# A change to a kernel

A Trainium2 kernel in raw Bass. Each change is traced through the code before it is run; then its result is given, and at the end why.

## The inputs

From the reference program:

~~~python
kernel_name = 'mk_conv_seq_d2_conv_nchw512_r2_c64233'
~~~

The reference program's inputs, by name, type and shape:

~~~text
x: float32 [8, 256, 48, 48]
L0_conv_Wk: float32 [256, 256]
L0_conv_bk: float32 [256]
L0_conv_Wq: float32 [256, 256]
L0_conv_bq: float32 [256]
L0_conv_Wv: float32 [256, 256]
L0_conv_bv: float32 [256]
L0_conv_Wp: float32 [256, 256]
L0_conv_bp: float32 [256]
L1_conv_w_qkv: float32 [768, 256]
L1_conv_w_dw: float32 [768, 1, 5, 5]
L1_conv_w_pw: float32 [96, 8, 8]
L1_conv_w_proj: float32 [256, 512]
L1_conv_bn_gamma: float32 [256]
L1_conv_bn_beta: float32 [256]
~~~

## The kernel

This version passes the check below. Parts that the changes do not touch are left out, as marked.

~~~python
from contextlib import ExitStack
import concourse.bass as bass
from concourse import mybir
from concourse.alu_op_type import AluOpType as ALU
ACT = mybir.ActivationFunctionType
F32 = mybir.dt.float32
F32R = mybir.dt.float32r
AX = mybir.AxisListType
P = 128
NIMG, C, H, W = 8, 256, 48, 48
HW = H * W
CT = C // P
CHUNK = 8 * W
NCH = HW // CHUNK
HEADS0, HD0 = 8, 32
PAIR = 2 * P
NPAIR = HW // PAIR
DIM, SCALE5 = 8, 5
NU = 6
# ... lines 20 to 22 left out
NG = 8
PY, PX = H // 2, W // 4
PLANE = PY * PX
ROW = PX + 1
PADDED = (PY + 1) * ROW
COLUMNS = (2, 3, 0, 1)
NB = 16
# ... lines 30 to 34 left out
XPART = HW // 4
DT, AG = -(-NG * PADDED // P), HW // (2 * P)
DG = -(-DT // 2)
QPAD = DT * P
REST = 2 * QPAD + 3 * HALF + 2 * HW + HB * PLANE + 2 * (P + 1) - 4 * CT * HW
PRODUCTS = ((0, 0, 0), (0, 1, 0), (2, 0, 1), (2, 1, 1))
SEG = (0, None, DG, 2 * DG)
NTR = 2 * DG
SPIN = HW // 2
SPINS = [[lane // 16 * 16 + 2 * k + lane % 2 for lane in range(32)] for k in range(DIM)]
def slot_of(product):
    _, source, half = PRODUCTS[product]
    return 2 * source + half
def wait_count(eng, sem, value):
    if isinstance(value, int) and value <= 0:
        return
    eng.wait_ge(sem, value)
def settle(eng, value):
    return value if isinstance(value, int) else eng.snap(value)
def image_of(array, i):
    return array[i] if isinstance(i, int) else array[bass.ds(i, 1)].rearrange("o p c t -> p (o c) t")
def cut(array, *shapes):
    pieces, first = [], 0
    for shape in shapes:
        size = 1
        for n in shape:
            size *= n
        names = "abc"[:len(shape)]
        pieces.append(array[:, first:first + size].rearrange(
# ... lines 64 to 70 stand in the diff
        def ps(name, shape):
            return ctx.enter_context(nc.psum_tensor(name, shape, F32))
        xs = sb("xs", [P, 2, CT, HW])
        xhi = sb("xhi", [P, 2, CT, HW], F32R)
        xlo = sb("xlo", [P, 2, CT, HW], F32R)
        wkqv = sb("wkqv", [P, CT, 3 * C])
        whi = sb("whi", [P, CT, 3 * C], F32R)
        wlo = sb("wlo", [P, CT, 3 * C], F32R)
        wp = sb("wp", [P, CT, C])
        bqv = sb("bqv", [P, 2, C])
        bkp = sb("bkp", [P, 2, CT])
        ident = sb("ident0", [P, P])
        mask32 = sb("mask32", [P, P])
        keys = sb("keys", [P, CT, HW])
        nmax = sb("nmax", [P, CT])
        ksum = sb("ksum", [P, CT])
        rk = sb("rk", [P, CT])
        vT = sb("vT", [P, HW // P, C])
        ekT = sb("ekT", [P, 2, 2, C])
        ctxm = sb("ctxm", [P, CT, P])
        qs = sb("qs", [P, NPAIR, 2, HEADS0, HD0])
        qmx = sb("qmx", [P, 2, 2 * HEADS0])
        qsm = sb("qsm", [P, 2, 2 * HEADS0])
        qrc = sb("qrc", [P, 2, 2 * HEADS0])
        mthi = sb("mthi", [P, CT, C], F32R)
        mtlo = sb("mtlo", [P, CT, C], F32R)
        qnhi = sb("qnhi", [P, 2, CT, PAIR], F32R)
        qnlo = sb("qnlo", [P, 2, CT, PAIR], F32R)
        kx = ps("kx", [P, 2, 512])
        qv = ps("qv", [P, 4, 512])
        ep = ps("ep", [P, 2, 512])
        def ebank(n):
# ... lines 103 to 116 stand in the diff
        PIECES = 4
        PIECE = HW // PIECES
        x_first = [sem(f"l0_x_first{s}") for s in range(PIECES)]
        def piece(array, par, s):
            return array[:, par, :, s * PIECE:(s + 1) * PIECE]
        def split_input(eng, par, it):
            eng.wait_ge(x_in[1 - par], (it + 1) * 16)
            return 1 - par
        block = ctx.enter_context(nc.Block())
        @block.sync
        def _(sp):
            sp.dma_start(wkqv[:], dram["wkqv"]).then_inc(wkqv_in, 16)
            for s in range(PIECES):
                sp.dma_start(piece(xs, 0, s), dram["x"][0][:, :, s * PIECE:(s + 1) * PIECE]).then_inc(x_first[s], 16)
# ... lines 131 to 136 stand in the diff
                    stored = settle(sp, (it + 1) * 16)
                    here = settle(sp, 2 * it + par)
                    there = settle(sp, 2 * it + par + 2)
                    sp.wait_ge(x1_done, written)
                    sp.dma_start(image_of(dram["x1"], here),
# ... lines 142 to 153 stand in the diff
            pe.wait_ge(w_lo, 1)
            def product3(out, left, right, start, stop):
                (lhi, llo), (rhi, rlo) = left, right
                nc.tensor.matmul(out, lhi, rhi, start=start, stop=False, skip_group_check=True)
                nc.tensor.matmul(out, lhi, rlo, start=False, stop=False, skip_group_check=True)
                return nc.tensor.matmul(out, llo, rhi, start=False, stop=stop, skip_group_check=True)
            def image(n, par):
                def x_part(kc, first, size):
                    return tuple(x[:, par, kc, first:first + size] for x in (xhi, xlo))
                def w_part(kc, first, size):
                    return tuple(w[:, kc, first:first + size] for w in (whi, wlo))
                def key_group(g):
                    m, c = g // NCH, g % NCH
                    if n == 0 and m == 0:
                        pieces = -(-(c + 1) * CHUNK // PIECE)
                        pe.wait_ge(hi_ready, pieces)
                        pe.wait_ge(lo_ready, pieces)
                    if g < 2:
                        wait_count(pe, x1_done, n * NPAIR - 1 + g)
                    else:
                        pe.wait_ge(k_freed, n * NK + g - 1)
                    for kc in range(CT):
                        mm = product3(kx[:, (g + 1) % 2, :CHUNK], w_part(kc, m * P, P), x_part(kc, c * CHUNK, CHUNK),
                                      kc == 0, kc == CT - 1)
                    mm.then_inc(k_filled, 1)
                def token_major(g):
# ... lines 180 to 183 left out
                    for t in range(2):
                        for kc in range(CT):
                            mm = product3(qv[:, 2 * (g % 2) + t, :], x_part(kc, (2 * g + t) * P, P),
                                          w_part(kc, C, 2 * C), kc == 0, kc == CT - 1)
                    mm.then_inc(qv_filled, 1)
                def turn_keys(g):
                    if g == 0:
                        pe.wait_ge(exp_done, (n + 1) * CT)
# ... lines 192 to 199 left out
                def context(g):
                    pe.wait_ge(e_freed, n * NE + g + 1)
                    pe.wait_ge(v_done, n * NPAIR + g + 1)
                    if g == 0:
                        pe.wait_ge(k_freed, (n + 1) * NK)
# ... lines 205 to 238 left out
                if n:
                    pe.wait_ge(hi_ready, (n + 1) * PIECES)
                    pe.wait_ge(lo_ready, (n + 1) * PIECES)
                for g in range(NK):
                    key_group(g)
                if n == 0:
                    pe.wait_ge(w_in, 16 * NW)
# ... lines 246 to 267 left out
            for it in range(1, NIMG // 2):
# ... lines 269 to 271 left out
        def _(act):
            act.wait_ge(wkqv_in, 16)
            nc.scalar.copy(whi[:], wkqv[:]).then_inc(w_hi, 1)
            def high(par, s):
                nc.scalar.copy(piece(xhi, par, s), piece(xs, par, s)).then_inc(hi_ready, 1)
# ... lines 277 to 279 left out
            act.wait_ge(w_in, 16 * NW)
            def image(n, par, it, nxt):
                def exponentials(g):
                    act.wait_ge(e_filled, n * NE + g + 1)
                    wait_count(act, ctx_step, n * NPAIR + g - 1)
                    nc.scalar.copy(ekT[:, g % 2], ebank(g)).then_inc(e_freed, 1)
# ... lines 286 to 289 left out
                for g in range(NK):
                    m, c = g // NCH, g % NCH
                    act.wait_ge(k_filled, n * NK + g + 1)
                    nc.scalar.activation(keys[:, m, c * CHUNK:(c + 1) * CHUNK], kx[:, (g + 1) % 2, :CHUNK],
                                         ACT.Identity, bias=bkp[:, 0, m:m + 1]).then_inc(k_freed, 1)
                wait_count(act, rk_ready, n)
                for m in range(CT):
                    act.wait_ge(nmax_ready, n * CT + m + 1)
                    nc.scalar.activation(keys[:, m, :], keys[:, m, :], ACT.Exp, bias=nmax[:, m:m + 1],
                                         accum_out=ksum[:, m:m + 1]).then_inc(exp_done, 1)
                for g in range(NPAIR):
# ... lines 301 to 303 left out
                    if nxt and 3 <= g < 3 + PIECES:
                        if g == 3:
                            wait_count(act, qv_filled, n * NPAIR)
# ... lines 307 to 309 left out
                def queries(g):
                    act.wait_ge(e_filled, n * NE + NPAIR + g + 1)
                    wait_count(act, x_filled, n * NPAIR + (g - 1 if g >= 2 else 0))
                    nc.scalar.copy(qnhi[:, g % 2], ebank(NPAIR + g)).then_inc(e_freed, 1)
# ... lines 314 to 326 left out
            for it in range(1, NIMG // 2 - 1):
                for par in range(2):
                    image(2 * it + par, par, it, True)
            for par in range(2):
                image(NIMG - 2 + par, par, NIMG // 2 - 1, par == 0)
        @block.gpsimd
        def _(pool):
            def low(n, par, s):
                pool.wait_ge(hi_ready, n * PIECES + s + 1)
                nc.gpsimd.tensor_tensor(piece(xlo, par, s), piece(xs, par, s), piece(xhi, par, s).bitcast(F32),
                                        ALU.subtract).then_inc(lo_ready, 1)
# ... lines 338 to 348 left out
            for it in range(1, NIMG // 2 - 1):
                for par in range(2):
                    image(2 * it + par, par, True)
            for par in range(2):
                image(NIMG - 2 + par, par, par == 0)
        @block.vector
        def _(dve):
            dve.wait_ge(w_hi, 1)
            nc.vector.tensor_tensor(wlo[:], wkqv[:], whi[:].bitcast(F32), ALU.subtract).then_inc(w_lo, 1)
            for s in range(PIECES):
                dve.wait_ge(hi_ready, s + 1)
                nc.vector.tensor_tensor(piece(xlo, 0, s), piece(xs, 0, s), piece(xhi, 0, s).bitcast(F32),
                                        ALU.subtract).then_inc(lo_ready, 1)
            dve.wait_ge(w_in, 16 * NW)
            def image(n, par):
                def values(g):
                    dve.wait_ge(qv_filled, n * NPAIR + g + 1)
# ... lines 366 to 369 left out
                def shift_q(g):
# ... lines 371 to 379 left out
                    nc.vector.tensor_tensor(qh, qh, qmx[:, g % 2].rearrange("p (h o) -> p h o", o=1).to_broadcast(
                        [P, 2 * HEADS0, HD0]), ALU.subtract).then_inc(q_shifted, 1)
# ... lines 382 to 388 left out
                def low_q(g):
                    dve.wait_ge(e_freed, n * NE + NPAIR + g + 1)
                    wait_count(dve, x_filled, n * NPAIR + (g - 1 if g >= 2 else 0))
                    nc.vector.tensor_tensor(qnlo[:, g % 2], ebank(NPAIR + g), qnhi[:, g % 2].bitcast(F32),
                                            ALU.subtract).then_inc(qnlo_ready, 1)
# ... lines 394 to 401 left out
                wait_count(dve, exp_done, n * CT)
                for m in range(CT):
                    dve.wait_ge(k_freed, n * NK + (m + 1) * NCH)
                    nc.vector.tensor_reduce(nmax[:, m:m + 1], keys[:, m, :], AX.X, ALU.max,
                                            negate=True).then_inc(nmax_ready, 1)
# ... lines 407 to 412 left out
                dve.wait_ge(exp_done, (n + 1) * CT)
# ... lines 414 to 416 left out
                dve.wait_ge(ctx_step, (n + 1) * NPAIR)
                nc.vector.tensor_tensor(ctxm[:], kx[:, 0, 0:CT * P].rearrange("p (h k) -> p h k", h=CT),
                                        mask32[:].rearrange("p (o k) -> p o k", o=1).to_broadcast([P, CT, P]),
                                        ALU.mult).then_inc(ctx_masked, 1)
                low_q(0)
                low_q(1)
                dve.wait_ge(rk_ready, n + 1)
                for h in range(CT):
                    dve.wait_ge(mthi_ready, n * CT + h + 1)
                    nc.vector.scalar_tensor_tensor(out=mtlo[:, h], in0=mbank(h), scalar=rk[:, h:h + 1],
                                                   in1=mthi[:, h].bitcast(F32), op0=ALU.mult, op1=ALU.subtract
                                                   ).then_inc(mtlo_ready, 1)
                for g in range(NPAIR):
                    if 1 <= g < NPAIR - 1:
                        low_q(g + 1)
                    add_x(g)
            for par in range(2):
                image(par, par)
# ... lines 435 to 441 stand in the diff
        def ps(name, shape):
            return ctx.enter_context(nc.psum_tensor(name, shape, F32))
        whi = sb("w1hi", [P, CT, NU, P], F32R)
        wlo = sb("w1lo", [P, CT, NU, P], F32R)
        wproj = sb("wproj", [P, 4, C])
        taps = sb("taps", [P, 2, NB, DIM + KROWS * NG])
        wc = sb("wc", [P, NB, KROWS, DIM, NG])
        ident = sb("ident1", [P, P])
        mask8 = sb("mask8", [P, 2, P])
        headsel = sb("headsel", [P, 2, 2, 32])
# ... lines 452 to 458 stand in the diff
        dsel = sb("dsel", [P, 4, 2, 32])
        mt = sb("mt1", [P, 4, C])
        rhi = sb("rhi", [P, 2, CHUNK], F32R)
        rlo = sb("rlo", [P, 2, CHUNK], F32R)
        spun = sb("spun", [P, 2, SPIN])
        sums = sb("sums", [P, 2, DIM])
        vkd = sb("vkd", [P, 2, DIM + 1])
        pj = ps("pj", [P, 2, 512])
        cv = ps("cv", [P, 2, 512])
# ... lines 468 to 486 stand in the diff
        NDEN = NCH // 2
        NLAY = 16
        Y_CHUNKS = {1: (0, 1), 2: (2, 3), 3: (4, 5)}
        SPREADS = {(0, 5): range(0, 2), (0, 6): range(2, 5), (0, 7): range(5, 8),
                   **{(1, j): range(8 + 2 * j, 10 + 2 * j) for j in range(NG)}}
        spread_raw = stage.rearrange("p h j n -> p (h j n)")[:, 0:8 * P].rearrange("p (c j h) -> p c j h", c=2, j=4)
        def inner(b, plane):
            first = plane * PADDED + ROW
            return qpad[:, b, first:first + WINDOW].rearrange("p (r c) -> p r c", c=ROW)[
                :, :, (0 if plane % 4 >= 2 else 1):(PX if plane % 4 >= 2 else PX + 1)]
        def ring(n, h):
            return (2 * n + h) % 3
        def ring_at(n, h):
            return ((2 * n + h) // 3 + 1) * 16
        def x_part(array, s):
            return array[:, :, s * XPART:(s + 1) * XPART]
        def laid_at(i, u):
            return (NU // 2 * i + u // 2 + 1) * NLAY
        def tiles_of(p, g):
            return range(min(2, DT - 2 * g) if PRODUCTS[p][1] == 0 else 2)
        def raw_slot(p):
            return 1 if p == 2 else 0
        def groups_of(p):
            return DG if PRODUCTS[p][1] == 0 else AG
        def bc_bank(i, k):
            return (cv if i is last_image and k % 4 >= 2 else tr)[:, k % 2]
        def y_bank(k):
            return (cv if k % 4 < 2 else tr)[:, k % 2]
        def shares(groups, first, last):
            return [range(groups * max(0, min(c, last) - first) // (last - first),
                          groups * max(0, min(c + 1, last) - first) // (last - first)) for c in range(NG)]
        def unit_at(i, u):
            return (i, u) if u < NU else (i + 1, u - NU)
# ... lines 520 to 529 stand in the diff
            def replicate(i, u):
                n = i * NU + u
                sp.wait_ge(pj_freed, (n + 1) * NG)
                if n >= 2:
                    for h in range(2):
                        sp.wait_ge(rep_in[ring(n - 2, h)], ring_at(n - 2, h))
                sp.dma_start(dram["padded"][u % 2].rearrange("l p n -> p l n"),
                             qpad[:, u % 2, 0:NG * PADDED].rearrange("p (l n) -> p l n", l=NG)
                             ).then_inc(padded_out[u % 2], 16)
                replica(i, u, 0)
            def replica(i, u, h):
                n = i * NU + u
                size = HB * PADDED + ROW - 1 if h == 0 else HB * PADDED - 1
                sp.wait_ge(padded_out[u % 2], (n // 2 + 1) * 16)
                if 2 * n + h >= 3:
                    sp.wait_ge(cv_filled, (n - 1) * NG + (4 if h else 0))
                rows = dram["padded"][u % 2]
                sp.dma_start(rep[:, ring(n, h), 0:size], bass.AP(
                    rows.tensor, rows.offset + h * HB * PADDED, [[NB * PADDED, P // 2], [1, 2], [1, size]])).then_inc(rep_in[ring(n, h)], 16)
            def lay_store(i, u, halves=range(2)):
                for h in halves:
                    sp.wait_ge(cv_freed, i * (NU * NG) + u * NG + 4 * (h + 1))
                    wait_count(sp, lay_done[u % 2][h], laid_at(i, u - 2))
                    sp.dma_start(dram["phases"][u % 2, 4 * h:4 * h + 4].rearrange("j p n -> p j n"), stage[:, h]
                                 ).then_inc(lay_stored[u % 2][h], 16)
            def lay_load(i, u):
                part, half = PARTS[u], HALVES[u]
                dst = kva[:, part - 1] if part else q[:, 2 + half]
# ... lines 558 to 563 stand in the diff
                    sp.wait_ge(lay_stored[u % 2][h], laid_at(i, u))
                    sp.dma_start(dst[h:P:2], dram["phases"][u % 2, 4 * h:4 * h + 4].rearrange(
                        "j (k o) n -> (j k) (o n)", o=NG)).then_inc(lay_done[u % 2][h], 16)
            def image(i, nxt):
                for u in range(NU):
                    if u + 2 < NU or nxt:
                        ahead, v = unit_at(i, u + 2)
                        sp.wait_ge(wc_ready, 2 * (i * NU + u) + 2)
                        sp.dma_start(taps[:, v % 2], dram["taps"][v]).then_inc(taps_in[v % 2], 16)
                    lay_store(i, u, [0])
                    if u + 1 < NU or nxt:
                        replica(*unit_at(i, u + 1), 1)
                    lay_store(i, u, [1])
                    if u == 3:
                        lay_load(i, 2)
                    if u != 2:
                        lay_load(i, u)
                    if u == 3:
                        sp.wait_ge(pj_filled, i * (NU * NG) + NU * NG)
                        sp.dma_start(x1[:], dram["x1"][i + 1 if nxt else i]).then_inc(x_in if nxt else x_again, 16)
# ... lines 584 to 588 left out
            def store_y(at, chunks):
                span = slice(chunks[0] * CHUNK, (chunks[-1] + 1) * CHUNK)
                sp.dma_start(image_of(dram["y"], at)[:, :, span], q[:, 2:4, span]).then_inc(y_out, 16)
            replicate(0, 0)
            replica(0, 0, 1)
            replicate(0, 1)
            for i in range(NIMG):
                image(i, i + 1 < NIMG)
            sp.wait_ge(y_out, 16 * len(Y_CHUNKS) * (NIMG - 1))
            sp.wait_ge(cv_filled, NIMG * NU * NG)
            for u in (NU - 2, NU - 1):
                for h in range(2):
                    sp.wait_ge(lay_done[u % 2][h], laid_at(NIMG - 1, u))
            sp.wait_ge(tr_filled, NIMG * NTR + AG)
            sp.wait_ge(vkd_ready, 2 * NIMG - 1)
            sp.wait_ge(dsel_ready, 4 * NIMG)
            sp.wait_ge(q_copied, 2 * NIMG)
            for n, (y, x, loaded) in enumerate(early):
                sp.dma_start(y, dram["y"][n]).then_inc(loaded, 16)
                if x is not None:
# ... lines 609 to 616 stand in the diff
                        pe.wait_ge(xlo_ready, 4 * i + c // 2 + 1)
                    g = i * (NU * NG) + u * NG + c
                    wait_count(pe, pj_freed, g - 1)
                    for kc in range(CT):
                        high, low = (a[:, kc, c * PLANE:(c + 1) * PLANE] for a in (xhi[:], xlo[:]))
                        nc.tensor.matmul(pj[:, c % 2, :PLANE], whi[:, kc, u, :], high, start=(kc == 0), stop=False)
                        nc.tensor.matmul(pj[:, c % 2, :PLANE], whi[:, kc, u, :], low, start=False, stop=False)
                        mm = nc.tensor.matmul(pj[:, c % 2, :PLANE], wlo[:, kc, u, :], high, start=False, stop=(kc == CT - 1))
                    mm.then_inc(pj_filled, 1)
            def convolve(i, u, j):
                if j == 0:
                    pe.wait_ge(rep_in[ring(i * NU + u, 0)], ring_at(i * NU + u, 0))
                if j == 4:
                    pe.wait_ge(rep_in[ring(i * NU + u, 1)], ring_at(i * NU + u, 1))
                if j % 4 == 0:
                    pe.wait_ge(wc_ready, 2 * (i * NU + u) + j // 4 + 1)
                wait_count(pe, cv_freed, i * (NU * NG) + u * NG + j - 1)
                if 2 <= u <= 4 and j == 0:
                    wait_count(pe, y_freed, 2 * NCH * i - (10, 6, 2)[u - 2])
                for dy in range(KROWS):
                    for b in range(2):
                        first = (2 * (j % 4) + b) * PADDED + dy * ROW
                        window = rep[:, ring(i * NU + u, j // 4), first:first + WINDOW].rearrange("p (r c) -> p r c", c=ROW)[:, :, 0:PX]
# ... lines 640 to 643 left out
            def product(i, p, groups):
                u, source, _ = PRODUCTS[p]
                base = i * NTR + SEG[p]
                last = groups_of(p) - 1
                def step(g):
                    pe.wait_ge(tr_freed, base + g + 1)
                    if g == 0:
                        wait_count(pe, vk_freed, 2 * i + (p + 1) // 2)
                        pe.wait_ge(ones_set, 1)
# ... lines 653 to 656 left out
                for g in groups:
                    if g == 0 and source == 0:
                        pe.wait_ge(pj_freed, i * (NU * NG) + (u + 2) * NG)
# ... lines 660 to 666 left out
                    for t in tiles_of(p, g):
                        for kv in range(2):
                            first = (2 * g + t) * P
                            src = (kva if source else qpad)[:, kv, first:first + P]
# ... lines 671 to 720 left out
            def output(i, chunks, u):
# ... lines 722 to 725 left out
                for c in chunks:
                    for m in range(CT):
                        k = 2 * c + m
                        if c >= chunks[0] + 2:
# ... lines 730 to 772 left out
                        turn_product(i, 0)
                    if u == 3:
                        project_product(i, 0)
            project(0, 0)
            project(0, 1)
            pe.wait_ge(w_in, 16 * NW)
            pe.wait_ge(spread_ready, 1)
            image(0, False, True)
            for i in range(1, NIMG - 1):
                image(i, True, True)
            image(NIMG - 1, True, False)
            turn_product(last_image, 3)
            project_product(last_image, 3)
            denominators(last_image, 0)
            denominators(last_image, 1)
            spread_out(last_image, range(8))
            denominators(last_image, 2)
            spread_out(last_image, range(8, 4 * NCH))
            output(last_image, range(NCH), None)
# ... lines 792 to 803 stand in the diff
                    act.wait_ge(padded_out[u % 2], (NU // 2 * i + u // 2) * 16)
                    if u in (0, 1):
                        act.wait_ge(tr_filled, i * NTR)
                    if u in (2, 3):
                        act.wait_ge(tr_filled, i * NTR + DG)
                    if u in (4, 5):
                        act.wait_ge(tr_filled, (i + 1) * NTR)
                    if u == 0 or u == 1:
                        wait_count(act, q_copied, 2 * (i - 1) + u + 1)
                for c in chunks:
                    act.wait_ge(pj_filled, i * (NU * NG) + u * NG + c + 1)
                    nc.scalar.copy(inner(u % 2, c), pj[:, c % 2, :PLANE].rearrange("p (r c) -> p r c", c=PX)
                                   ).then_inc(pj_freed, 1)
# ... lines 817 to 822 stand in the diff
                    op = nc.scalar.activation(
                        q[:, HALVES[u], l * PLANE:(l + 2) * PLANE].rearrange("p (l r c) -> p l r c", l=2, r=PY),
                        pair.rearrange("p l (r c) -> p l r c", c=ROW)[:, :, :, 0:PX], ACT.Relu)
                op.then_inc(q_copied, 1)
            def convolve(i, u, j):
                if j % 4 == 0:
                    wait_count(act, lay_stored[(u - 1) % 2][j // 4], laid_at(i, u - 1))
                act.wait_ge(cv_filled, i * (NU * NG) + u * NG + j + 1)
                nc.scalar.activation(stage[:, j // 4, j % 4], cv[:, j % 2, :PLANE], ACT.Copy if PARTS[u] == 2 else ACT.Relu
                                     ).then_inc(cv_freed, 1)
            def product(i, p, groups):
                base = i * NTR + SEG[p]
                for g in groups:
                    act.wait_ge(tr_filled, base + g + 1)
                    wait_count(act, vk_step, base + (g - 1 if g >= 2 else 0))
                    bank = tr[:, g % 2, :].rearrange("p (x t c) -> p x t c", x=2, t=2)
                    n = len(tiles_of(p, g))
                    if PRODUCTS[p][1] == 0:
                        nc.scalar.activation(kvT[:, g % 2, 0, 0:n, 0:P], bank[:, 0, 0:n], ACT.Relu)
                        nc.scalar.copy(kvT[:, g % 2, 1, 0:n, 0:P], bank[:, 1, 0:n]).then_inc(tr_freed, 1)
                    else:
                        nc.scalar.copy(kvT[:, g % 2, :, :, 0:P], bank).then_inc(tr_freed, 1)
                    if g == groups_of(p) - 1:
                        act.wait_ge(vk_step, base + groups_of(p))
                        wait_count(act, dsel_ready, 4 * i + 1 if p == 3 else 4 * (i - 1) + p + 1)
                        nc.scalar.copy(vkraw[:, raw_slot(p), :], vk[:, 0:P + 1]).then_inc(vk_freed, 1)
            def round_reciprocals(i, d):
                act.wait_ge(r_ready, i * NDEN + d + 1)
                wait_count(act, bc_filled, 4 * NCH * i + (8 if d == 2 else 0))
                nc.scalar.copy(rhi[:, d % 2, :], rcp[:, (d % 2) * CHUNK:(d % 2 + 1) * CHUNK]).then_inc(rhi_ready, 1)
            def turn_product(i, p):
                act.wait_ge(sa_filled, 4 * i + p + 1)
                nc.scalar.copy(vkmT[:, p % 2, :], ao[:, 0:P]).then_inc(sa_freed, 1)
            def project_product(i, p):
# ... lines 857 to 859 left out
                nc.scalar.copy(mt[:, slot_of(p), :], ao[:, P:P + C]).then_inc(sb_freed, 1)
            def output(i, chunks):
                for c in chunks:
                    for m in range(CT):
                        act.wait_ge(y_filled, 2 * NCH * i + 2 * c + 2)
                        nc.scalar.copy(q[:, 2 + m, c * CHUNK:(c + 1) * CHUNK], y_bank(2 * c + m)[:, :CHUNK]
# ... lines 866 to 910 left out
            act.wait_ge(w_in, 16 * NW)
            nc.scalar.copy(spread[:], spread_raw).then_inc(spread_ready, 1)
            image(0, False, True)
            for i in range(1, NIMG - 1):
                image(i, True, True)
            image(NIMG - 1, True, False)
# ... lines 917 to 922 left out
        def _(pool):
            nc.gpsimd.memset(rep[:, :, HB * PADDED:], 0.0)
            nc.gpsimd.memset(qpad[:], 0.0).then_inc(zeroed, 1)
            nc.gpsimd.memset(kvT[:, :, 1, :, P:P + 1], 1.0).then_inc(ones_set, 1)
            pool.wait_ge(w_in, 16 * NW)
# ... lines 928 to 944 left out
            def weights(i, u, halves=range(2)):
                for h in halves:
# ... lines 947 to 956 left out
                    op.then_inc(wc_ready, 1)
            def attend(i, ds):
                for d in ds:
                    pool.wait_ge(rhi_ready, i * NDEN + d + 1)
                    wait_count(pool, bc_filled, 4 * NCH * i + (8 if d == 2 else 0))
                    nc.gpsimd.tensor_tensor(rlo[:, d % 2, :], rcp[:, (d % 2) * CHUNK:(d % 2 + 1) * CHUNK],
                                            rhi[:, d % 2, :].bitcast(F32), ALU.subtract).then_inc(rlo_ready, 1)
            weights(0, 0)
            for i in range(NIMG):
                if i:
                    masked(i - 1, 3)
                weights(i, 1, [0])
                if i:
                    attend(i - 1, [0])
                weights(i, 1, [1])
                if i:
                    attend(i - 1, [1, 2])
                weights(i, 2)
                masked(i, 0)
                weights(i, 3)
                masked(i, 1)
                weights(i, 4)
                masked(i, 2)
                weights(i, 5)
                if i != last_image:
                    weights(i + 1, 0)
            masked(last_image, 3)
            attend(last_image, range(NDEN))
# ... lines 985 to 997 stand in the diff
                if share[0] == 0:
                    for u in (PRODUCTS[p][0], PRODUCTS[p][0] + 1):
                        for h in range(2):
                            dve.wait_ge(lay_done[u % 2][h], laid_at(i, u))
                def turn(t):
                    piece = slice(t // DIM * SPIN, (t // DIM + 1) * SPIN)
                    wait_count(dve, spun_summed, first + t - 1)
                    nc.vector.stream_shuffle(spun[:, t % 2], vc[:, piece], SPINS[t % DIM]).then_inc(spun_ready, 1)
                def add(t):
                    piece = slice(t // DIM * SPIN, (t // DIM + 1) * SPIN)
                    out = (sums[:, 0] if t < DIM else sums[:, 1])[:, t % DIM:t % DIM + 1]
                    dve.wait_ge(spun_ready, first + t + 1)
                    nc.vector.scalar_tensor_tensor(out=spun[:, t % 2], in0=kc[:, piece], scalar=1.0, in1=spun[:, t % 2],
                                                   op0=ALU.mult, op1=ALU.mult, accum_out=out).then_inc(spun_summed, 1)
                for t in share:
                    if t == 0:
                        turn(0)
                    if t + 1 < 16:
                        turn(t + 1)
                    add(t)
                if share[-1] == 15:
                    wait_count(dve, dsel_ready, 4 * (i - 1) + p + 1)
                    nc.vector.tensor_reduce(vkd[:, p // 2, DIM:DIM + 1], kc, AX.X, ALU.add)
                    dve.wait_ge(spun_summed, first + 16)
# ... lines 1022 to 1035 left out
            def statistics(i, chunks):
                for c in chunks:
# ... lines 1038 to 1040 left out
            def bnst_at(i, m, c):
                if isinstance(i, int):
                    return bnst[:, m, i, c, :]
                return bnst[:, m, bass.ds(i, 1), c, :].rearrange("p o s -> p (o s)")
# ... lines 1045 to 1065 left out
            for i in range(1, NIMG):
# ... lines 1067 to 1073 left out
def phase_out(nc, dram, sem, bnst, q, x1, early, x_again):
    with ExitStack() as ctx:
        def sb(name, shape):
            return ctx.enter_context(nc.sbuf_tensor(name, shape, F32))
        xb = sb("xb", [P, 2, CT, HW])
# ... lines 1079 to 1086 left out
        g_in, stat, root, load0, load4, scaled, summed, store0, store1, store2, store3, store4 = (
            sem(f"out_{n}") for n in
            "g_in stat root load0 load4 scaled summed store0 store1 store2 store3 store4".split())
        y_third, _, load3 = early[2]
        buffers = ((q[:, 2:4, :], x1[:], load0), *early[:2], (y_third, xb[:, 0], load3), (q[:, 0:2, :], xb[:, 1], load4))
        store = (store0, store1, store2, store3, store4)
        NB = len(buffers)
        order = (NIMG - 1, *range(NIMG - 1))
        block = ctx.enter_context(nc.Block())
        @block.sync
        def _(sp):
            sp.dma_start(gb[:], dram["gb"]).then_inc(g_in, 16)
            for k in range(len(early), NIMG):
# ... lines 1100 to 1102 left out
                if k > len(early):
                    sp.dma_start(y, dram["y"][order[k]]).then_inc(loaded, 16)
                sp.dma_start(x, dram["x1"][order[k]]).then_inc(loaded, 16)
        @block.scalar
        def _(act):
            def store_out(k):
                act.wait_ge(summed, k + 1)
                act.dma_start(dram["out"][order[k]], buffers[k % NB][0]).then_inc(store[k % NB], 16)
# ... lines 1111 to 1113 left out
            for k in range(NIMG):
                y, _, loaded = buffers[k % NB]
# ... lines 1116 to 1122 left out
            store_out(NIMG - 1)
            for r in range(NB):
                act.wait_ge(store[r], 16 * len(range(r, NIMG, NB)))
        @block.vector
        def _(dve):
# ... lines 1128 to 1132 left out
            for m in range(CT):
                step(nc.vector.bn_aggr(agg[:, m], bnst[:, m].rearrange("p i c s -> p (i c s)")))
            step(nc.vector.tensor_scalar(ve[:], agg[:, :, 1], EPS_BN, None, ALU.add))
            dve.wait_ge(root, 1)
            dve.wait_ge(g_in, 16)
            step(nc.vector.reciprocal(r0[:], rt[:]))
            step(nc.vector.tensor_tensor(t0[:], r0[:], r0[:], ALU.mult))
            step(nc.vector.tensor_tensor(t0[:], t0[:], ve[:], ALU.mult))
            step(nc.vector.tensor_scalar(t0[:], t0[:], -0.5, 1.5, ALU.mult, ALU.add))
            step(nc.vector.tensor_tensor(r0[:], r0[:], t0[:], ALU.mult))
            step(nc.vector.tensor_tensor(sc[:], r0[:], gb[:, 0], ALU.mult))
            step(nc.vector.tensor_tensor(t0[:], agg[:, :, 0], sc[:], ALU.mult))
            nc.vector.tensor_tensor(sh[:], gb[:, 1], t0[:], ALU.subtract).then_inc(stat, 1)
            for k in range(NIMG):
                y, x, _ = buffers[k % NB]
                dve.wait_ge(scaled, k + 1)
                if k == 0:
                    dve.wait_ge(x_again, 16)
                nc.vector.tensor_tensor(y, y, x, ALU.add).then_inc(summed, 1)
def build(nc, dram):
    with ExitStack() as ctx:
# ... lines 1154 to 1160 stand in the diff
        y_third = nc.alloc_sbuf_tensor_at("y_third", [P, CT, HW], F32, offset=nc.sbuf_base)
        xhi = ctx.enter_context(nc.sbuf_tensor("x1hi", [P, CT, HW], F32R))
        work = ctx.enter_context(nc.sbuf_tensor("work", [P, 4 * CT * HW + REST + 2 * CHUNK], F32))
        x_again = sem("out_x_again")
# ... lines 1165 to 1171 stand in the diff
    a = {n: np.ascontiguousarray(v) for n, v in inputs.items()}
    def columns(v, parts):
        return v.reshape(parts, P).T
    out = {}
    x = a["x"].reshape(NIMG, CT, P, PY, 2, PX, 4)[..., list(COLUMNS)]
    out["x"] = x.transpose(0, 2, 1, 4, 6, 3, 5).reshape(NIMG, P, CT, HW)
    wkqv = np.concatenate([a["L0_conv_Wk"].T, a["L0_conv_Wq"].T, a["L0_conv_Wv"].T], 1)
    out["wkqv"] = wkqv.reshape(CT, P, 3 * C).transpose(1, 0, 2)
    out["wp"] = a["L0_conv_Wp"].T.reshape(CT, P, C).transpose(1, 0, 2)
    out["bqv"] = np.broadcast_to(np.stack([a["L0_conv_bq"], a["L0_conv_bv"]]), (P, 2, C))
    out["bkp"] = np.stack([columns(a["L0_conv_bk"], CT), columns(a["L0_conv_bp"], CT)], 1)
    rows = np.array([[3 * DIM * h + DIM * PARTS[u] + d for h in range(16 * HALVES[u], 16 * HALVES[u] + 16)
                      for d in range(DIM)] for u in range(NU)])
    by_dim = rows.reshape(NU, NB, DIM).transpose(0, 2, 1).reshape(NU, P)
    wq = a["L1_conv_w_qkv"][by_dim]
    out["wqkv"] = wq.transpose(2, 0, 1).reshape(CT, P, NU, P).transpose(1, 0, 2, 3)
    pw = a["L1_conv_w_pw"][rows[:, ::DIM] // DIM]
    pwe = np.broadcast_to(pw.transpose(3, 0, 1, 2)[:, None], (NG, DIM, 2, NU, NB, DIM)).reshape(P, NU, NB, DIM)
    dw = a["L1_conv_w_dw"].reshape(-1, SCALE5, SCALE5)[rows].reshape(NU, NB, DIM, SCALE5, SCALE5)
# ... lines 1191 to 1216 left out
def kernel(**inputs):
# ... lines 1218 to 1221 left out
    arrays, dram = {}, {}
    for name, a in layouts(inputs).items():
        arrays[f"in_{name}"] = a
        dram[name] = nc.dram_tensor(f"in_{name}", a.shape, mybir.dt.from_np(a.dtype), kind="ExternalInput").ap()
    for name in ("x1", "y"):
        dram[name] = nc.dram_tensor(f"scratch_{name}", (NIMG, P, CT, HW), F32).ap()
    dram["padded"] = nc.dram_tensor("scratch_padded", (2, NG, P, PADDED), F32).ap()
    dram["phases"] = nc.dram_tensor("scratch_phases", (2, NG, P, PLANE), F32).ap()
    dram["out"] = nc.dram_tensor("out_0", (NIMG, P, CT, HW), F32, kind="ExternalOutput").ap()
    build(nc, dram)
    r = _run(nc, [arrays], core_ids=[0])
    got = r.results[0]["out_0"]
    got = got.reshape(NIMG, P, CT, 2, 4, PY, PX)[:, :, :, :, [COLUMNS.index(k) for k in range(4)]]
    return _np.ascontiguousarray(got.transpose(0, 2, 1, 5, 3, 6, 4)).reshape(NIMG, C, H, W)
~~~

## The check

Each version is built for the chip and then run in the instruction-level simulator with its race detector on. The run must end, and the outputs must be finite and agree with the reference within bounds. A version can fail by a data race, a semaphore race, a deadlock, NaN or inf, wrong values, a read of memory that it has not written, or a refusal by the build. The simulator fills memory that was never written with NaN and refuses most reads of bytes that still belong to an earlier tile.

## Change 1, to the kernel above

~~~diff
--- before.py
+++ after.py
@@ -64,7 +64,7 @@
             f"p ({' '.join(names)}) -> p {' '.join(names)}", **{k: n for k, n in zip(names, shape)}))
         first += size
     return pieces
-def phase_l0(nc, dram, sem):
+def phase_l0(nc, dram, sem, ahead, x_out):
     with ExitStack() as ctx:
         def sb(name, shape, dtype=F32):
             return ctx.enter_context(nc.sbuf_tensor(name, shape, dtype))
@@ -103,14 +103,14 @@
             return ep[:, n % 2, :].rearrange("p (t c) -> p t c", t=2)
         def mbank(h):
             return kx[:, 1, 0:C] if h == 0 else qv[:, 2, 0:C]
-        (w_in, wkqv_in, w_hi, w_lo, x_in0, x_in1, x_out0, x_out1, hi_ready, lo_ready, k_filled, k_freed, nmax_ready, exp_done,
+        (w_in, wkqv_in, w_hi, w_lo, x_in0, x_in1, hi_ready, lo_ready, k_filled, k_freed, nmax_ready, exp_done,
          qv_filled, v_done, q_added, e_filled, e_freed, ctx_step, ctx_masked, rk_ready, m_filled, mthi_ready, mtlo_ready, qnlo_ready, q_maxed,
          q_shifted, q_exp, q_summed, q_recip, q_ready, x_filled, x1_done) = (
             sem(f"l0_{n}") for n in (
-                "w_in wkqv_in w_hi w_lo x_in0 x_in1 x_out0 x_out1 hi_ready lo_ready k_filled k_freed nmax_ready exp_done "
+                "w_in wkqv_in w_hi w_lo x_in0 x_in1 hi_ready lo_ready k_filled k_freed nmax_ready exp_done "
                 "qv_filled v_done q_added e_filled e_freed ctx_step ctx_masked rk_ready m_filled mthi_ready mtlo_ready qnlo_ready q_maxed "
                 "q_shifted q_exp q_summed q_recip q_ready x_filled x1_done").split())
-        x_in, x_out = (x_in0, x_in1), (x_out0, x_out1)
+        x_in = (x_in0, x_in1)
         NW = 5
         NE = 2 * NPAIR
         NK = CT * NCH
@@ -131,6 +131,8 @@
             for dst, name in ((wp, "wp"), (bqv, "bqv"), (bkp, "bkp"), (ident, "ident"), (mask32, "mask32")):
                 sp.dma_start(dst[:], dram[name]).then_inc(w_in, 16)
             sp.dma_start(xs[:, 1], dram["x"][1]).then_inc(x_in[1], 16)
+            x1_first, wqkv1, x1_in, w1_in = ahead
+            sp.dma_start(wqkv1[:], dram["wqkv"]).then_inc(w1_in, 16)
             for it in range(0, NIMG // 2 - 1):
                 for par in range(2):
                     written = settle(sp, (2 * it + par + 1) * NPAIR)
@@ -142,12 +144,12 @@
                                  xs[:, par]).then_inc(x_out[par], 16)
                     sp.wait_ge(x_out[par], stored)
                     sp.dma_start(xs[:, par], image_of(dram["x"], there)).then_inc(x_in[par], 16)
+            sp.wait_ge(qv_filled, (NIMG - 1) * NPAIR)
+            sp.dma_start(x1_first[:], dram["x1"][0]).then_inc(x1_in, 16)
             for par in range(2):
                 n = NIMG - 2 + par
                 sp.wait_ge(x1_done, (n + 1) * NPAIR)
                 sp.dma_start(dram["x1"][n], xs[:, par]).then_inc(x_out[par], 16)
-            for par in range(2):
-                sp.wait_ge(x_out[par], 16 * NIMG // 2)
         @block.tensor
         def _(pe):
             pe.wait_ge(w_hi, 1)
@@ -435,7 +437,7 @@
             for it in range(1, NIMG // 2):
                 for par in range(2):
                     image(2 * it + par, par)
-def phase_l1(nc, dram, sem, bnst, q, x1, xhi, xlo, work, early, x_again):
+def phase_l1(nc, dram, sem, bnst, q, x1, xhi, xlo, work, early, x_again, ahead, x_stored):
     with ExitStack() as ctx:
         def sb(name, shape, dtype=F32):
             return ctx.enter_context(nc.sbuf_tensor(name, shape, dtype))
@@ -452,7 +454,7 @@
         spread = sb("spread", [P, 2, 4, P], F32R)
         qpad, rep, kva, stage, vkraw = cut(work, (2, QPAD), (3, HB * PADDED + ROW), (2, HW), (2, HB // 2, PLANE), (2, P + 1))
         rcp = work[:, 4 * CT * HW + REST:4 * CT * HW + REST + 2 * CHUNK]
-        wqkv = kva.rearrange("p t n -> p (t n)")[:, 0:CT * NU * P].rearrange("p (k u m) -> p k u m", k=CT, u=NU)
+        _, wqkv, x_in, w_first = ahead
         kvT = sb("kvT", [P, 2, 2, 2, P + 1])
         vkm = sb("vkm", [P, 2, P])
         vkmT = sb("vkmT", [P, 2, P])
@@ -468,19 +470,19 @@
         tr = ps("tr", [P, 2, 512])
         vk = ps("vk", [P, 512])
         ao = ps("ao", [P, 512])
-        (w_in, w_first, taps_in0, taps_in1, x_in, zeroed, ones_set, wc_ready, pj_filled, pj_freed,
+        (w_in, taps_in0, taps_in1, zeroed, ones_set, wc_ready, pj_filled, pj_freed,
          padded_out0, padded_out1, cv_filled, cv_freed, lay_stored0, lay_stored1, lay_stored2, lay_stored3, lay_done0, lay_done1, lay_done2, lay_done3, spun_ready, spun_summed, vkd_ready, tr_filled, tr_freed, vk_step, vk_freed,
          vkm_ready, dsel_ready, sa_filled, sa_freed, sb_filled, sb_freed, den_filled, den_freed, r_ready,
          bc_filled, bc_freed, q_copied, rhi_ready, rlo_ready, spread_ready, y_filled, y_freed, bn_done, y_out) = (
             sem(f"l1_{n}") for n in (
-                "w_in w_first taps_in0 taps_in1 x_in zeroed ones_set wc_ready pj_filled pj_freed "
+                "w_in taps_in0 taps_in1 zeroed ones_set wc_ready pj_filled pj_freed "
                 "padded_out0 padded_out1 cv_filled cv_freed lay_stored0 lay_stored1 lay_stored2 lay_stored3 lay_done0 lay_done1 lay_done2 lay_done3 spun_ready spun_summed vkd_ready tr_filled tr_freed vk_step vk_freed "
                 "vkm_ready dsel_ready sa_filled sa_freed sb_filled sb_freed den_filled den_freed r_ready "
                 "bc_filled bc_freed q_copied rhi_ready rlo_ready spread_ready y_filled y_freed bn_done y_out").split())
         taps_in = (taps_in0, taps_in1)
         padded_out = (padded_out0, padded_out1)
         rep_in = [sem(f"l1_rep_in{r}") for r in range(3)]
-        w_split, xhi_ready, xlo_ready = sem("l1_w_split"), sem("l1_xhi_ready"), sem("l1_xlo_ready")
+        w_split, w_rest, xhi_ready, xlo_ready = sem("l1_w_split"), sem("l1_w_rest"), sem("l1_xhi_ready"), sem("l1_xlo_ready")
         lay_stored, lay_done = ((lay_stored0, lay_stored1), (lay_stored2, lay_stored3)), ((lay_done0, lay_done1), (lay_done2, lay_done3))
         NFIRST, NW = 1, 5
         last_image = NIMG - 1
@@ -520,10 +522,8 @@
         block = ctx.enter_context(nc.Block())
         @block.sync
         def _(sp):
-            sp.dma_start(wqkv[:], dram["wqkv"]).then_inc(w_first, 16)
             for u in range(2):
                 sp.dma_start(taps[:, u], dram["taps"][u]).then_inc(taps_in[u], 16)
-            sp.dma_start(x1[:], dram["x1"][0]).then_inc(x_in, 16)
             sp.dma_start(spread_raw, dram["spread"]).then_inc(w_in, 16)
             for dst, name in ((wproj, "wproj"), (ident, "ident"), (mask8, "mask8"), (headsel, "headsel")):
                 sp.dma_start(dst[:], dram[name]).then_inc(w_in, 16)
@@ -558,6 +558,8 @@
                 if part:
                     wait_count(sp, vkd_ready, 2 * i + (1 if u >= 2 else 0))
                 else:
+                    for stored in x_stored:
+                        sp.wait_ge(stored, 16 * NIMG // 2)
                     wait_count(sp, y_out, 16 * len(Y_CHUNKS) * i)
                     wait_count(sp, bn_done, 2 * NCH * i)
                 for h in range(2):
@@ -609,8 +611,9 @@
                     sp.dma_start(x, dram["x1"][n]).then_inc(loaded, 16)
         @block.tensor
         def _(pe):
-            pe.wait_ge(w_split, 2)
             def project(i, u, chunks=range(NG)):
+                if i == 0 and chunks[0] == 0:
+                    pe.wait_ge(w_split if u < 2 else w_rest, 2)
                 for c in chunks:
                     if u == 0 and c % 2 == 0:
                         pe.wait_ge(xhi_ready, 4 * i + c // 2 + 1)
@@ -792,12 +795,13 @@
         @block.scalar
         def _(act):
             act.wait_ge(w_first, 16 * NFIRST)
-            nc.scalar.copy(whi[:], wqkv).then_inc(w_split, 1)
+            nc.scalar.copy(whi[:, :, 0:2], wqkv[:, :, 0:2]).then_inc(w_split, 1)
             def high(i, s):
                 act.wait_ge(x_in, 16 * (i + 1))
                 nc.scalar.copy(x_part(xhi, s), x_part(x1, s)).then_inc(xhi_ready, 1)
             for s in range(4):
                 high(0, s)
+            nc.scalar.copy(whi[:, :, 2:], wqkv[:, :, 2:]).then_inc(w_rest, 1)
             act.wait_ge(zeroed, 1)
             def project(i, u, chunks=range(NG)):
                 if chunks[0] == 0 and not (isinstance(i, int) and i == 0 and u < 2):
@@ -817,6 +821,9 @@
             def copy_queries(i, u):
                 act.wait_ge(pj_freed, i * (NU * NG) + (u + 1) * NG)
                 wait_count(act, y_filled, 2 * NCH * i)
+                if i == 0:
+                    for stored in x_stored:
+                        act.wait_ge(stored, 16 * NIMG // 2)
                 for l in range(0, NG, 2):
                     first = l * PADDED + ROW + (0 if l % 4 >= 2 else 1)
                     pair = qpad[:, u % 2, first:first + 2 * PADDED].rearrange("p (l n) -> p l n", l=2)[:, :, 0:WINDOW]
@@ -985,13 +992,15 @@
         @block.vector
         def _(dve):
             dve.wait_ge(w_split, 1)
-            nc.vector.tensor_tensor(wlo[:], wqkv, whi[:].bitcast(F32), ALU.subtract).then_inc(w_split, 1)
+            nc.vector.tensor_tensor(wlo[:, :, 0:2], wqkv[:, :, 0:2], whi[:, :, 0:2].bitcast(F32), ALU.subtract).then_inc(w_split, 1)
             def low(i, parts):
                 for s in parts:
                     dve.wait_ge(xhi_ready, 4 * i + s + 1)
                     nc.vector.tensor_tensor(x_part(xlo, s), x_part(x1, s), x_part(xhi, s).bitcast(F32),
                                             ALU.subtract).then_inc(xlo_ready, 1)
             low(0, range(4))
+            dve.wait_ge(w_rest, 1)
+            nc.vector.tensor_tensor(wlo[:, :, 2:], wqkv[:, :, 2:], whi[:, :, 2:].bitcast(F32), ALU.subtract).then_inc(w_rest, 1)
             def spin(i, p, share):
                 first = (2 * i + p // 2) * 16
                 kc, vc = kva[:, 0], kva[:, 1]
@@ -1154,7 +1163,12 @@
         def sem(name):
             return ctx.enter_context(nc.semaphore(name))
         bnst = ctx.enter_context(nc.sbuf_tensor("bnst", [P, CT, NIMG, NCH, 6], F32))
-        phase_l0(nc, dram, sem)
+        first = -(-nc.sbuf_base // 32) * 32
+        x1_first = nc.alloc_sbuf_tensor_at("x1_first", [P, CT, HW], F32, offset=first + 2 * CT * HW * 4)
+        wqkv = nc.alloc_sbuf_tensor_at("wqkv1", [P, CT, NU, P], F32, offset=nc.sbuf_top - CT * NU * P * 4)
+        ahead = (x1_first, wqkv, sem("l1_x_in"), sem("l1_w_first"))
+        x_stored = (sem("l0_x_out0"), sem("l0_x_out1"))
+        phase_l0(nc, dram, sem, ahead, x_stored)
         q = ctx.enter_context(nc.sbuf_tensor("q", [P, 4, HW], F32))
         x1 = ctx.enter_context(nc.sbuf_tensor("x1", [P, CT, HW], F32))
         xlo = nc.alloc_sbuf_tensor_at("x1lo", [P, CT, HW], F32R, offset=nc.sbuf_base - CT * HW * 4)
@@ -1165,7 +1179,7 @@
         parts = cut(work, *[(CT, HW)] * 4)
         early = ((parts[0], parts[1], sem("out_load1")), (parts[2], parts[3], sem("out_load2")),
                  (y_third[:], None, sem("out_load3")))
-        phase_l1(nc, dram, sem, bnst, q, x1, xhi, xlo, work, early, x_again)
+        phase_l1(nc, dram, sem, bnst, q, x1, xhi, xlo, work, early, x_again, ahead, x_stored)
         phase_out(nc, dram, sem, bnst, q, x1, early, x_again)
 def layouts(inputs):
     import numpy as np
~~~

### Trace

1. The hunks in order.
- `phase_l0` gains `ahead`, `x_out`.
- `x_out0`, `x_out1` leave the local semaphore list; `x_out` comes from `build`.
- L0 sync: new load `wqkv1[:] <- dram["wqkv"]`, +16 on `l1_w_first`.
- L0 sync: wait `qv_filled >= 63`, new load `x1_first[:] <- dram["x1"][0]`, +16 on `l1_x_in`; the final `x_out[par] >= 64` waits are removed.
- `phase_l1` gains `ahead`, `x_stored`; `wqkv`, `x_in`, `w_first` come from `ahead`; new `w_rest`.
- L1 sync: the first loads of `wqkv` and `x1` are removed; `lay_load` into `q` waits on `x_stored`.
- L1 PE: `w_split`/`w_rest` waits move into `project`.
- L1 ACT and DVE: the weight split is cut into units 0:2 and 2:; `copy_queries` waits on `x_stored` at i = 0.
- `build`: `x1_first` at `first + 2*CT*HW*4`, `wqkv1` at the top of SBUF.

2. Shape of the new weight load. `wqkv1` is [128, 2, 6, 128], 1536 floats or 6144 bytes a partition. The L0 tile `wkqv` is [128, 2, 768], also 1536 floats, under a differently spelled key. As printed, `layouts` writes `out["wkqv"]` for L0 and `out["wqkv"]` for L1, and `dram["wqkv"]` has shape [P, CT, NU, P]. The shapes agree.

3. Does `wqkv1` overlap a live L0 tile? L0 bytes per partition: `bnst` 2·8·6·6·4 = 2304; `xs`, `xhi`, `xlo` 36864 each = 110592; `wkqv`, `whi`, `wlo` 18432; `wp` 2048; `bqv` 2048; `bkp` 16; `ident`, `mask32` 1024; `keys` 18432; three statistics 24; `vT` 18432; `ekT` 4096; `ctxm` 1024; `qs` 9·2·256·4 = 18432; `qmx`, `qsm`, `qrc` 384; `mthi`, `mtlo` 4096; `qnhi`, `qnlo` 8192. The total is 209576. The Trainium skill page "SBUF — State Buffer" gives about 208 KiB usable, 212992 bytes. That leaves 3416 bytes, less than 6144. With that figure `wqkv1` starts at 206848, while `qnhi` spans 201384 to 205480 and `qnlo` spans 205480 to 209576, before padding. `wqkv1` would then cover the last 2728 bytes of `qnlo`. The value of `nc.sbuf_top` is not printed; with the whole 224 KiB there would be no overlap, so this stays a possible fault. If it holds, the load into `wqkv1` and the write of `qnlo` in `low_q` have no wait between them, since DVE in L0 never waits on `l1_w_first`.

4. Where `x1_first` lies. `first` is the aligned address after `bnst`, which is where `xs` starts. `xs` takes 2·CT·HW·4 = 36864 bytes, so `x1_first` covers the next 18432 bytes, `xhi[:, 0]`. In L1, `q` takes 4·2304·4 = 36864 bytes from `first`, and `x1` follows. `x1_first` has the bytes of `x1` and of `xhi[:, 0]`.

5. Is `xhi[:, 0]` free at the load? Parity 0 last holds image 6. PE reads it in `key_group` and `token_major`, and each `token_major` ends with `then_inc(qv_filled, 1)`. NPAIR = 2304/256 = 9, so image 0 ends at 9, image 3 at 36 and image 6 at 63, the waited value. The Trainium skill page "TensorE: Matmul & The Clock Gate" states that matmuls complete in program order, so 63 covers the `key_group` reads as well. `low` on GpSimd reads `xhi` pieces of image 6 and increments `lo_ready`, which PE waits on at (6+1)·4 = 28 before image 6. ACT's `high` writes of that parity lie behind `hi_ready >= 28`. Image 7 has `nxt` false, so parity 0 is not written again. `add_x` is left out. The printed accesses are ordered.

6. Source of that load. `dram["x1"][0]` is stored at it = 0, par = 0, followed by `sp.wait_ge(x_out[0], 16)` on the same sequencer. The read comes after the full count.

7. First read of the early data. `high(0, s)` waits `x_in >= 16` and reads `x_part(x1, s)`. The removed line `sp.dma_start(x1[:], dram["x1"][0])` was the only write under the name `x1` before that read. The bytes are now written under `x1_first`, and `x1` is allocated afterwards. The simulator refuses most reads of bytes that still belong to an earlier tile. The passing alias `xlo` over `x1` has each part written under its own name in `low` before PE reads it, so it is no precedent. `phase_l1` discards `ahead[0]` with `_`. This read of `x1` follows on every schedule that reaches L1.

8. The same question for `wqkv`. It is written and read under the one name `wqkv1`, behind `w_first >= 16`. If step 3's overlap holds, `qnlo` overwrote part of it. Whether L1 tiles reach those 6144 bytes cannot be summed, because `HALF`, `HB` and `KROWS` are left out.

9. `x_in` counts. The early load gives 16, and `image(i)` adds 16 at u = 3 for i = 0 to 6. `high(i, s)` waits 16·(i+1): 16, 32, up to 128 at i = 7. The counts equal the earlier ones provided the value survives the block boundary; the Trainium skill does not say what happens to it there.

10. The removed final waits. The last stores read `xs[:, 0]` and `xs[:, 1]`, the bytes of `q`. Each `x_out[par]` reaches 4·16 = 64. The printed writers of `q` in L1 are `lay_load` with part 0, which now waits 64 on both, `copy_queries` at i = 0, which does too, and `output`, which follows `copy_queries` on ACT. The first DRAM reads of `dram["x1"][6]` and `[7]` come at u = 3 of images 5 and 6 on the sync sequencer, after an earlier `lay_load` wait. Other L1 tiles lie above `q`. These accesses are covered.

11. The weight split. `w_split` goes to 1 from ACT and to 2 from DVE after its wait at 1; PE waits 2 for u = 0, 1. `w_rest` goes to 1 after `high(0, 3)` and to 2 from DVE after `low(0, range(4))`; PE waits 2 for u = 2 to 5 of image 0. ACT's second copy needs only `w_first` and `x_in`, so there is no cycle. Each count has one possible source. The slices are F32 or F32R in SBUF, as before.

12. Ranking. Step 3 would come first in time, at `low_q(0)` or `low_q(1)` of image 0, as a race between the DMA and the DVE write, but it depends on the unprinted `nc.sbuf_top`. Step 7 rests on printed lines and holds on every schedule: `high(0, 0)` reads `x1`, whose bytes were last written as `x1_first`. The forecast is a refused read of another tile's bytes, with a data race as the second candidate.

Verdict before the run: it reads memory that it has not written, or goes out of bounds (chance of passing: 27 in 100).

### Result

The version read memory that it had not written, or went out of bounds.

~~~text
RuntimeError: Attempt to read data for sbuf tensor x1 (id: 36) accessed memory that's potentially conflicting with
  - x1_first_49 (line 1167, 
~~~

## Trying a fix

Step 7 found this fault: the refused tensor is `x1` (id 36), and the conflicting `x1_first_49`, from line 1167, is the early load's name; the message is cut there. The repair must give load and reads one name, everywhere, while the block stays reserved.

~~~diff
--- before.py
+++ after.py
@@ -1171,5 +1171,6 @@
         phase_l0(nc, dram, sem, ahead, x_stored)
         q = ctx.enter_context(nc.sbuf_tensor("q", [P, 4, HW], F32))
-        x1 = ctx.enter_context(nc.sbuf_tensor("x1", [P, CT, HW], F32))
+        ctx.enter_context(nc.sbuf_tensor("x1", [P, CT, HW], F32))
+        x1 = x1_first
         xlo = nc.alloc_sbuf_tensor_at("x1lo", [P, CT, HW], F32R, offset=nc.sbuf_base - CT * HW * 4)
         y_third = nc.alloc_sbuf_tensor_at("y_third", [P, CT, HW], F32, offset=nc.sbuf_base)
~~~

Both later phases now read and reload the tensor that the early load wrote, and the unnamed reservation keeps the addresses of `xlo`, `xhi` and `work`. No count or space total changes. The ACT copy of `wqkv` precedes the refused read on ACT, so units 0:2 were already readable. What remains is a hidden conflict in units 2:, or in the removed `x_out` waits; both look ordered by the printed lines. Chance of passing: 84 in 100.

The patched version passed the check.

The run confirms that the name mismatch was the refused fault and that no second one followed; nothing was run on a chip. The patch only quiets the check: bytes, waits and the early load are unchanged, and nothing is given up. The try's "everywhere" asks more of a repair than it needs, since later images are loaded under the name they are read by. The forecast's "unnamed reservation" still carries the name `x1`; it is only unbound.

## Why change 1 failed

The rule is the simulator's: most reads of bytes that still belong to an earlier tile are refused when they are made under a later tile's name, although the address is the same. Before the change, the DMA into `x1[:]` at the start of L1 protected the reads in `high` and `low`, because it wrote the bytes under the name they read.

By the code, a chip would read the right bytes behind the same semaphore, so only the checker objects (not run).

The trace in hindsight. Step 7 decided it. Step 3's possible second fault, `wqkv1` over `qnlo`, rested on taking 212992 bytes as the unprinted `nc.sbuf_top`; its total of 209576 recounts correctly. The patched version keeps that placement and load, and no race or conflict was reported, so the doubt is settled for the simulator, along with step 8. Step 9's doubt about `l1_x_in` crossing the block boundary is settled there too, since the patched version keeps its counts and passed. Step 5 left `add_x` unseen. Step 10's claim that `output` follows `copy_queries`, and with it the try's "ordered by the printed lines" for the removed `x_out` waits, rested on left-out lines.

To carry over. When a load is moved into an earlier phase through a tensor placed by address over a later tensor, check that the first readers use the name under which the bytes were written, or that a write under the later name precedes them.
